# A change to a kernel

A Trainium2 kernel in Tile. Each change is traced through the code before it is run; then its result is given, and at the end why.

## The inputs

From the reference program:

~~~python
kernel_name = 'mk_gps_d1_gnn_r16_e137e6'
~~~

The reference program's inputs, by name, type and shape:

~~~text
x: float32 [625, 512]
src: int32 [10625]
dst: int32 [10625]
edge_attr_512: float32 [10625, 512]
L0_gnn_path_coeffs: float32 [64]
L0_gnn_path_indices: int32 [64, 3]
L0_mix_W_qkv: float32 [512, 1536]
L0_mix_random_matrix: float32 [64, 32]
L0_mix_W_out: float32 [512, 512]
L0_mix_b_out: float32 [512]
L0_ffn_Wr: float32 [512, 64]
L0_ffn_sWg: float32 [2, 512, 512]
L0_ffn_sWu: float32 [2, 512, 512]
L0_ffn_sWd: float32 [2, 512, 512]
L0_ffn_Wg: float32 [64, 512, 512]
L0_ffn_Wu: float32 [64, 512, 512]
L0_ffn_Wd: float32 [64, 512, 512]
~~~

## The kernel

This version passes the check below.

~~~python
from contextlib import ExitStack
import concourse.bass as bass
import concourse.tile as tile
from concourse import mybir
from concourse.masks import make_identity
from concourse._compat import with_exitstack
F32 = mybir.dt.float32
BF16 = mybir.dt.bfloat16
I32 = mybir.dt.int32
AF = mybir.ActivationFunctionType
ALU = mybir.AluOpType
AX = mybir.AxisListType
PSUM = bass.MemoryType.PSUM
DRAM = bass.MemoryType.DRAM
DVE, SPE = mybir.EngineType.DVE, mybir.EngineType.SP
N, D, E = 625, 512, 10625
TN, NT = 125, 5
TE, NTE = 128, 84
FULL = (NTE - 1) * TE
NPATH, NSEG, U = 64, 16, 32
WT = 2
NW = NTE // WT
T = 8
GROUPS = [(0, 4)] + [(t, T) for t in range(4, NTE, T)]
NG = len(GROUPS)
PB = 8
NX, K = 64, 6
NSTAT = 6
CLASSES = ((17, 125), (29, 96), (54, 64), (64, 32))
EPS = 1e-5
def slots_of(place):
    return next(c for p, c in CLASSES if place < p)
def node_tiles(g):
    t0, nt = GROUPS[g]
    lo = int(N * TE * t0 / E) - 20
    hi = int(N * TE * (t0 + nt) / E) + 20
    return [q for q in range(NT) if lo < (q + 1) * TN and hi >= q * TN]
@with_exitstack
def tile_gps(ctx: ExitStack, tc: tile.TileContext, x, src, dst, ea, pc, pi, wqkv, rmat, wout, bout,
             wr, swg, swu, swd, wg, wu, wd, out, dbg=None):
    nc = tc.nc
    const = ctx.enter_context(tc.tile_pool(name="const", bufs=1))
    keep = ctx.enter_context(tc.tile_pool(name="keep", bufs=1))
    dram = ctx.enter_context(tc.tile_pool(name="dram", bufs=1, space=DRAM))
    pre = ExitStack()
    gnn = pre.enter_context(tc.tile_pool(name="gnn", bufs=2))
    work = pre.enter_context(tc.tile_pool(name="work", bufs=2))
    psR = pre.enter_context(tc.tile_pool(name="psR", bufs=2, space=PSUM))
    psT = pre.enter_context(tc.tile_pool(name="psT", bufs=3, space=PSUM))
    psA = pre.enter_context(tc.tile_pool(name="psA", bufs=2, space=PSUM))
    ps1 = pre.enter_context(tc.tile_pool(name="ps1", bufs=1, space=PSUM))
    attc = ExitStack()
    wrc = ctx.enter_context(ExitStack())
    def tp(shape, name="tp"):
        return psT.tile(shape, F32, tag="tp", name=name)
    xn_d = dram.tile([N, D], F32, name="xn_d")
    hx_d = dram.tile([N, D + NX], F32, name="hx_d")
    eps = const.tile([128, 1], F32, name="eps")
    nc.vector.memset(eps, EPS)
    ei = gnn.tile([NTE, 2, TE], I32, tag="st_t", name="ei", bufs=1)
    nc.vector.memset(ei[:, 0, :], 0)
    nc.vector.memset(ei[:, 1, :], -1)
    warm = const.tile([128, 1], F32, name="warm")
    nc.scalar.activation(warm, eps, AF.Sqrt)
    xb = keep.tile([TN, NT, D], F32, name="xb")
    xr = x.rearrange("(q p) d -> p q d", p=TN)
    for k, s in enumerate((src, dst)):
        nc.scalar.dma_start(ei[:NTE - 1, k, :], s[0:FULL].rearrange("(t p) -> t p", p=TE))
        nc.scalar.dma_start(ei[NTE - 1:NTE, k, 0:E - FULL], s[FULL:E].rearrange("(o p) -> o p", o=1))
    for q in range(NT):
        nc.sync.dma_start(xb[:, q, :], xr[:, q, :])
    pint = const.tile([1, 3 * NPATH], I32, name="pint")
    nc.sync.dma_start(pint, pi.rearrange("(o p) k -> o (p k)", o=1))
    ident = const.tile([128, 128], F32, name="ident")
    make_identity(nc, ident)
    iot = const.tile([128, N], F32, name="iot")
    nc.gpsimd.iota(iot, pattern=[[1, N]], base=0, channel_multiplier=0, allow_small_or_imprecise_dtypes=True)
    row_i = const.tile([128, 1], I32, name="row_i")
    nc.gpsimd.iota(row_i, pattern=[[0, 1]], base=0, channel_multiplier=1)
    ones = const.tile([128, 128], F32, name="ones")
    nc.vector.memset(ones, 1.0)
    lohi = const.tile([128, 2, NTE], F32, name="lohi")
    for g, (t0, nt) in enumerate(GROUPS):
        qs = node_tiles(g)
        nc.gpsimd.memset(lohi[:, 0, t0:t0 + nt], float(qs[0] * TN))
        nc.gpsimd.memset(lohi[:, 1, t0:t0 + nt], float((qs[-1] + 1) * TN))
    ef = gnn.tile([NTE, 2, TE], F32, tag="ot_t", name="ef", bufs=1)
    nc.vector.tensor_copy(ef, ei)
    t = tp([128, 2, NTE])
    for k in range(2):
        nc.tensor.transpose(t[:, k, :], ef[:, k, :], ident[:NTE, :NTE])
    srcT = const.tile([128, NTE], I32, name="srcT")
    nc.vector.tensor_copy(srcT, t[:, 0, :])
    dstT = const.tile([128, NTE], F32, name="dstT")
    nc.vector.tensor_copy(dstT, t[:, 1, :])
    t = tp([128, NW])
    nc.tensor.matmul(t, ones[0:1, :], dstT[0:1, 0:NTE:WT], start=True, stop=True)
    mv = const.tile([TN, NT, 2], F32, name="mv")
    rs = const.tile([TN, NT], F32, name="rs")
    def stats(q):
        st = work.tile([TN, 6], F32, name="st")
        nc.vector.bn_stats(st, xb[:, q, :])
        nc.vector.bn_aggr(mv[:, q, :], st)
        nc.scalar.activation(rs[:, q:q + 1], mv[:, q, 1:2], AF.Sqrt, bias=eps[:TN, :])
    def normed(dst_ap, q):
        nc.vector.reciprocal(rs[:, q:q + 1], rs[:, q:q + 1])
        nc.vector.tensor_scalar(dst_ap, xb[:, q, :], mv[:, q, 0:1], rs[:, q:q + 1], op0=ALU.subtract, op1=ALU.mult)
    xns = []
    for q in range(NT):
        stats(q)
    for q in range(NT):
        if q == 0:
            xn_all = gnn.tile([128, T, D], F32, tag="x1_t", name="xn_all")
        xn = xn_all[:TN, q, :]
        xns.append(xn)
        normed(xn, q)
        nc.sync.dma_start(xn_d[q * TN:(q + 1) * TN, :], xn)
    base = const.tile([128, NW], F32, name="base")
    nc.vector.tensor_copy(base, t)
    rel = const.tile([128, NW, WT], F32, name="rel")
    nc.vector.tensor_tensor(rel, dstT.rearrange("p (w r) -> p w r", r=WT),
                            base.unsqueeze(2).to_broadcast([128, NW, WT]), op=ALU.subtract)
    relf = rel.rearrange("p w r -> p (w r)")
    bad = const.tile([128, NTE], F32, name="bad")
    nc.vector.tensor_tensor(bad, dstT, lohi[:, 0, :], op=ALU.is_lt)
    bad2 = const.tile([128, NTE], F32, name="bad2")
    nc.vector.tensor_tensor(bad2, dstT, lohi[:, 1, :], op=ALU.is_ge)
    nc.vector.tensor_tensor(bad, bad, bad2, op=ALU.add)
    nc.vector.scalar_tensor_tensor(bad, relf, 0.0, bad, op0=ALU.is_lt, op1=ALU.add)
    nc.vector.scalar_tensor_tensor(bad, relf, float(U), bad, op0=ALU.is_ge, op1=ALU.add)
    nbad = const.tile([128, 1], F32, name="nbad")
    nc.vector.tensor_reduce(nbad, bad[:, 0:NTE - 1], axis=AX.X, op=ALU.add)
    nc.vector.tensor_tensor(nbad[0:E - FULL], nbad[0:E - FULL], bad[0:E - FULL, NTE - 1:NTE], op=ALU.add)
    t = tp([128, 1])
    nc.tensor.matmul(t, ones, nbad, start=True, stop=True)
    slow = const.tile([128, 1], F32, name="slow")
    nc.vector.tensor_single_scalar(slow, t, 0.0, op=ALU.is_gt)
    slow_i = const.tile([1, 1], I32, name="slow_i")
    nc.vector.tensor_copy(slow_i, slow[0:1, :])
    off = const.tile([1, 3 * NPATH], I32, name="off")
    nc.vector.tensor_single_scalar(off, pint, 5, op=ALU.logical_shift_left)
    ea_t, x1_t = {}, {}
    def load_ea(g):
        t0, nt = GROUPS[g]
        a = gnn.tile([128, T, D], F32, name="ea_t")
        ea_t[g] = a
        nf = nt if t0 + nt < NTE else nt - 1
        nc.sync.dma_start(a[:, 0:nf, :], ea[t0 * TE:(t0 + nf) * TE, :].rearrange("(t p) d -> p t d", p=TE))
        if nf < nt:
            nc.gpsimd.memset(a[:, nf, :], 0.0)
            nc.sync.dma_start(a[0:E - FULL, nf, :], ea[FULL:E, :])
    def load_x1(g):
        t0, nt = GROUPS[g]
        b = gnn.tile([128, T, D], F32, name="x1_t")
        x1_t[g] = b
        for i in range(nt):
            nc.gpsimd.indirect_dma_start(out=b[:, i, :], out_offset=None, in_=xn_d,
                                         in_offset=bass.IndirectOffsetOnAxis(ap=srcT[:, t0 + i:t0 + i + 1], axis=0))
    def path_regs(b):
        _, regs = nc.values_load_multi_w_load_instructions(
            off[0:1, 3 * PB * b:3 * PB * (b + 1)], engines=[DVE], min_val=0, max_val=480,
            skip_runtime_bounds_check_because="path indices name one of 16 segments")
        return regs
    pcol = const.tile([128, 3], I32, name="pcol")
    ccol = const.tile([128, 1], F32, name="ccol")
    rr = const.tile([128, 64], F32, name="rr")
    nc.gpsimd.memset(rr, 0.0)
    bo = const.tile([1, D], F32, name="bo")
    wr_s = const.tile([128, 4, NX], F32, name="wr_s")
    wps = const.tile([128, NSEG, 2], F32, name="wps")
    def small_loads():
        for h in range(2):
            nc.sync.dma_start(pcol[h * 64:(h + 1) * 64, :], pi)
            nc.sync.dma_start(ccol[h * 64:(h + 1) * 64, :], pc.rearrange("(p o) -> p o", o=1))
            nc.sync.dma_start(rr[h * 64:(h + 1) * 64, h * 32:(h + 1) * 32], rmat)
        nc.sync.dma_start(bo, bout.rearrange("(o d) -> o d", o=1))
        nc.sync.dma_start(wr_s, wr.rearrange("(k p) e -> p k e", p=128))
    row = const.tile([128, 1], F32, name="row")
    r32 = const.tile([128, 2], F32, name="r32")
    blk4 = const.tile([128, 4], F32, name="blk4")
    nodeid = const.tile([128, NG], F32, name="nodeid")
    tri = const.tile([TN, TN], BF16, name="tri")
    shift = const.tile([TN, TN], BF16, name="shift")
    stay = const.tile([NX, 1], F32, name="stay")
    mov = const.tile([NX, 1], F32, name="mov")
    onesb = const.tile([TN, TN], BF16, name="onesb")
    twosb = const.tile([TN, TN], BF16, name="twosb")
    def constants_1():
        nc.vector.tensor_copy(row, row_i)
        r32_i = const.tile([128, 2], I32, name="r32_i")
        nc.vector.tensor_single_scalar(r32_i[:, 0:1], row_i, 31, op=ALU.bitwise_and)
        nc.vector.tensor_single_scalar(r32_i[:, 1:2], row_i, 5, op=ALU.arith_shift_right)
        nc.vector.tensor_copy(r32, r32_i)
        nc.vector.tensor_scalar(blk4, iot[:, 0:4], r32[:, 1:2], None, op0=ALU.is_equal)
    def constants_2():
        for g, (t0, nt) in enumerate(GROUPS):
            nw = nt // WT
            tmp = work.tile([128, 4], F32, name="tmp4")
            nc.vector.tensor_tensor(tmp[:, :nw], base[:, t0 // WT:t0 // WT + nw], blk4[:, :nw], op=ALU.mult)
            nc.vector.tensor_reduce(nodeid[:, g:g + 1], tmp[:, :nw], axis=AX.X, op=ALU.add)
        nc.vector.tensor_scalar(nodeid, nodeid, r32[:, 0:1], None, op0=ALU.add)
        pf = const.tile([128, 3], F32, name="pf")
        nc.vector.tensor_copy(pf, pcol)
        nc.vector.memset(wps, 0.0)
        for h in range(2):
            s = slice(h * 64, (h + 1) * 64)
            nc.vector.tensor_scalar(wps[s, :, h], iot[s, 0:NSEG], pf[s, 2:3], ccol[s, :], op0=ALU.is_equal,
                                    op1=ALU.mult)
        nc.vector.tensor_scalar(tri, iot[:TN, 0:TN], row[:TN, :], None, op0=ALU.is_gt)
        nc.vector.tensor_scalar(shift, ident[:TN, :TN], -1024.0, None, op0=ALU.mult)
        nc.vector.tensor_single_scalar(mov, row[:NX, :], float(NSTAT), op=ALU.is_ge)
        nc.vector.scalar_tensor_tensor(stay, row[:NX, :], float(NSTAT), row[:NX, :], op0=ALU.is_lt, op1=ALU.mult)
        nc.vector.memset(onesb, 1.0)
        nc.vector.memset(twosb, 2.0)
    masks = keep.tile([TN, NT, NX], BF16, name="masks")
    gates = keep.tile([TN, NT, NX], F32, name="gates")
    slots = keep.tile([TN, NT, NX], I32, name="slots")
    gover = keep.tile([TN, NT, NX], F32, name="gover")
    idx = keep.tile([128, NX], I32, name="idx")
    eid = keep.tile([1, NX], I32, name="eid")
    rank = keep.tile([NX, 1], F32, name="rank")
    ovf_i = keep.tile([1, NX + 1], I32, name="ovf_i")
    wpools, raw_n = {}, [0]
    NA, NB = 2, 11
    def raw(src_ap):
        i = raw_n[0] % (NA + NB)
        raw_n[0] += 1
        w = wpools["A" if i < NA else "B"].tile([128, 4, D], F32, tag="wr", name="wr")
        nc.sync.dma_start(w, src_ap)
        return w
    def expert_id(r, engine):
        ins, vs = nc.values_load_multi_w_load_instructions(
            eid[0:1, r:r + 1], engines=[engine], min_val=0, max_val=NX - 1, bass_reorder=False,
            skip_runtime_bounds_check_because="a permutation of the experts")
        for i in ins:
            tc.keep_in_program_order(i)
        return vs[0]
    def load_expert(r):
        ws = []
        v = expert_id(r, SPE) if r >= NSTAT else None
        for s in (wg, wu, wd):
            if v is None:
                ws.append(raw(s[r].rearrange("(k p) f -> p k f", p=128)))
            else:
                ws.append(raw(s.rearrange("e (k p) f -> p e k f", p=128)[:, bass.ds(v, 1)]
                              .rearrange("p o k f -> p (o k) f")))
        return ws
    wsh = {}
    def load_shared(e):
        wsh[e] = []
        for i, s in enumerate((swg, swu, swd)):
            w = wpools["S"].tile([128, 4, D], F32, tag=f"ws{i}", name=f"ws{i}")
            nc.sync.dma_start(w, s[e].rearrange("(k p) f -> p k f", p=128))
            wsh[e].append(w)
    def by_pair(ap):
        return ap.rearrange("r (s j v) -> r j s v", s=NSEG, v=2)
    def path_sum(src_t, rows, res):
        st = gnn.tile([128, 16, 128], F32, name="st_t", bufs=1)
        for j4 in range(4):
            t = tp([128, 4, 128])
            for j in range(4):
                c = (4 * j4 + j) * 128
                nc.tensor.transpose(t[:, j, :rows], src_t[:rows, c:c + 128], ident[:rows, :rows])
            nc.scalar.copy(st[:, 4 * j4:4 * j4 + 4, :rows], t[:, :, :rows])
            yield 430
        t = tp([128, 4, 128])
        for j4 in range(4):
            for j in range(4):
                nc.tensor.matmul(t[32 * j:32 * j + 32, j4, :rows], wps, st[:, 4 * j4 + j, :rows], start=True,
                                 stop=True)
        ot = gnn.tile([128, 4, 128], F32, name="ot_t", bufs=1)
        nc.scalar.copy(ot[:, :, :rows], t[:, :, :rows])
        yield 1100
        t = tp([128, 4, 128])
        for j4 in range(4):
            nc.tensor.transpose(t[:rows, j4, :], ot[:, j4, :rows], ident)
        res.append(t[:rows].rearrange("r a (b s v) -> r (a b) s v", s=NSEG, v=2))
        yield 430
    def slow_path(sp):
        acc = sp.tile([TN, NT, NPATH * U], F32, name="slow_acc")
        nc.vector.memset(acc, 0.0)
        xe = sp.tile([128, 2, D], F32, name="slow_x")
        nc.vector.memset(xe, 0.0)
        ix = sp.tile([128, 1], I32, name="slow_ix")
        dc = sp.tile([128, 1], F32, name="slow_dc")
        def tile_of_edges(tt, n):
            nc.sync.dma_start(xe[0:n, 1, :], ea[bass.ds(tt * TE, n), :])
            nc.vector.tensor_copy(ix, srcT[:, bass.ds(tt, 1)])
            nc.vector.tensor_copy(dc, dstT[:, bass.ds(tt, 1)])
            nc.gpsimd.indirect_dma_start(out=xe[:, 0, :], out_offset=None, in_=xn_d,
                                         in_offset=bass.IndirectOffsetOnAxis(ap=ix[:, 0:1], axis=0))
            pt = gnn.tile([128, NPATH, U], F32, tag="pt", name="slow_p")
            for b in range(NPATH // PB):
                regs = path_regs(b)
                for p in range(PB):
                    nc.vector.tensor_tensor(pt[:, b * PB + p, :], xe[:, 0, bass.ds(regs[3 * p], U)],
                                            xe[:, 1, bass.ds(regs[3 * p + 1], U)], op=ALU.mult)
            for q in range(NT):
                s = gnn.tile([128, TN], F32, tag="sel", name="slow_s")
                nc.vector.tensor_scalar(s, iot[:, q * TN:(q + 1) * TN], dc, None, op0=ALU.is_equal)
                for c in range(4):
                    t = tp([TN, D])
                    nc.tensor.matmul(t, s, pt[:, 16 * c:16 * c + 16, :].rearrange("p a u -> p (a u)"), start=True,
                                     stop=True)
                    a = acc[:, q, :].rearrange("r (u p) -> r u p", p=NPATH)[:, :, 16 * c:16 * c + 16]
                    nc.vector.tensor_tensor(a, t.rearrange("r (p u) -> r u p", u=U), a, op=ALU.add)
        with tc.For_i(0, NTE - 1, 1) as tt:
            tile_of_edges(tt, TE)
        nc.vector.memset(xe[:, 1, :], 0.0)
        tile_of_edges(NTE - 1, E - FULL)
        nc.vector.tensor_copy(row, row_i)
        for q in range(NT):
            res = []
            for _ in path_sum(acc[:, q, :], TN, res):
                pass
            nc.vector.tensor_tensor(by_pair(xb[:, q, :]), res[0], by_pair(xb[:, q, :]), op=ALU.add)
    watt = {}
    CH = ((0, 500), (500, 125))
    def load_watt(part, engine):
        w = att.tile([128, 4, D], F32, tag="watt", bufs=2, name=f"watt{part}")
        watt[part] = w
        if part == 3:
            engine.dma_start(w, wout.rearrange("(k p) c -> p k c", p=128))
        else:
            engine.dma_start(w, wqkv[:, part * D:(part + 1) * D].rearrange("(k p) c -> p k c", p=128))
    def feature_map(part, dst_t):
        w = watt[part]
        for mm in range(2):
            ys = []
            for m in (2 * mm, 2 * mm + 1):
                y = att.tile([128, N], F32, tag="yT", bufs=2, name="yT")
                ys.append(y)
                for a, n in CH:
                    t = tp([128, 512])
                    for k in range(4):
                        nc.tensor.matmul(t[:, :n], w[:, k, m * 128:(m + 1) * 128], xnT[:, k, a:a + n],
                                         start=(k == 0), stop=(k == 3))
                        if k == 1 and n > 128:
                            yield 1670
                    nc.scalar.copy(y[:, a:a + n], t[:, :n])
                    yield 860 if n < 128 else 1670
            for a, n in CH:
                t = tp([128, 512])
                for j in range(2):
                    nc.tensor.matmul(t[j * 64:(j + 1) * 64, :n], rr, ys[j][:, a:a + n], start=True, stop=True)
                ex = att.tile([128, 512], F32, tag="ex", name="ex", bufs=2)
                nc.scalar.activation(ex[:, :n], t[:, :n], AF.Relu, scale=-1.0)
                nc.scalar.activation(ex[:, :n], ex[:, :n], AF.Exp, scale=-1.0)
                yield 300 if n < 128 else 1000
                nc.vector.scalar_tensor_tensor(dst_t[:, mm, a:a + n], t[:, :n], 0.0, ex[:, :n], op0=ALU.max,
                                               op1=ALU.add)
    def attention():
        fT = att.tile([128, 2, N], F32, tag="fT", bufs=1, name="kfT")
        yield from feature_map(1, fT)
        load_watt(0, nc.sync)
        kf = att.tile([TN, NT, 256], F32, name="kf")
        for mm in range(2):
            for qs in ((0, 1, 2, 3), (4,)):
                t = tp([TN, 4, 128])
                for i, q in enumerate(qs):
                    nc.tensor.transpose(t[:, i, :], fT[:, mm, q * TN:(q + 1) * TN], ident)
                nc.scalar.copy(kf[:, qs[0]:qs[0] + len(qs), mm * 128:(mm + 1) * 128], t[:, :len(qs), :])
            yield 600
        kvs = []
        for mm in range(2):
            va = att.tile([TN, NT, 257], F32, name="va")
            nc.gpsimd.memset(va[:, :, 256:257], 1.0)
            for q in range(NT):
                t = tp([TN, 256])
                for k in range(4):
                    nc.tensor.matmul(t, xnT[:, k, q * TN:(q + 1) * TN], watt[2][:, k, mm * 256:(mm + 1) * 256],
                                     start=(k == 0), stop=(k == 3))
                nc.scalar.copy(va[:, q, 0:256], t)
                yield 1730
            t = tp([128, 257])
            for q in range(NT):
                nc.tensor.matmul(t, kf[:, q, mm * 128:(mm + 1) * 128], va[:, q, :], start=(q == 0),
                                 stop=(q == NT - 1))
            yield 2150
            kv = att.tile([128, 260], F32, name=f"kv{mm}")
            kvs.append(kv)
            nc.vector.tensor_tensor(kv[:, 0:256].rearrange("p (h f) -> p h f", h=4),
                                    t[:, 0:256].rearrange("p (h f) -> p h f", h=4),
                                    blk4.unsqueeze(2).to_broadcast([128, 4, 64]), op=ALU.mult)
            nc.vector.tensor_scalar(kv[:, 256:260], blk4, t[:, 256:257], None, op0=ALU.mult)
        load_watt(3, nc.sync)
        fT = att.tile([128, 2, N], F32, tag="fT", bufs=1, name="qfT")
        yield from feature_map(0, fT)
        for q in range(NT):
            z = att.tile([TN, D], F32, tag="yT", name="z", bufs=2)
            for mm in range(2):
                t = tp([TN, 260])
                nc.tensor.matmul(t, fT[:, mm, q * TN:(q + 1) * TN], kvs[mm], start=True, stop=True)
                yield 440
                rz = work.tile([TN, 4], F32, name="rz")
                nc.vector.tensor_scalar(rz, t[:, 256:260], 1e-6, None, op0=ALU.add)
                nc.vector.reciprocal(rz, rz)
                for h in range(4):
                    nc.scalar.activation(z[:, mm * 256 + h * 64:mm * 256 + (h + 1) * 64], t[:, h * 64:(h + 1) * 64],
                                         AF.Copy, scale=rz[:, h:h + 1])
            yield 0
            t = tp([128, 4, TN])
            for k in range(4):
                nc.tensor.transpose(t[:, k, :], z[:, k * 128:(k + 1) * 128], ident[:TN, :TN])
            zT = att.tile([128, 4, TN], F32, tag="ex", name="zT", bufs=2)
            nc.scalar.copy(zT, t)
            yield 430
            t = tp([TN, D])
            for k in range(4):
                nc.tensor.matmul(t, zT[:, k, :], watt[3][:, k, :], start=(k == 0), stop=False)
                if k == 1:
                    yield 1720
            nc.tensor.matmul(t, ones[0:1, :TN], bo, start=False, stop=True)
            yield 2570
            nc.vector.tensor_tensor(xb[:, q, :], t, xb[:, q, :], op=ALU.add)
            mixed.add(q)
        done.add("att")
    tab = ps1.tile([32, NX, 4, 2], F32, name="tab")
    zrow = const.tile([1, 512], BF16, name="zrow")
    def router(q):
        hx = work.tile([TN, D + NX], F32, tag="hx", name="hx", bufs=1)
        stats(q)
        nc.sync.dma_start(out[q * TN:(q + 1) * TN, :], xb[:, q, :])
        yield 0
        normed(hx[:, 0:D], q)
        yield 0
        t = tp([128, 4, TN])
        for k in range(4):
            nc.tensor.transpose(t[:, k, :], hx[:, k * 128:(k + 1) * 128], ident[:TN, :TN])
        hT = work.tile([128, 4, TN], F32, tag="hT", name="hT", bufs=1)
        nc.scalar.copy(hT, t)
        yield 430
        t = tp([TN, NX])
        for k in range(4):
            nc.tensor.matmul(t, hT[:, k, :], wr_s[:, k, :], start=(k == 0), stop=(k == 3))
        m8 = work.tile([TN, 8], F32, name="m8")
        nc.vector.max(m8, t)
        ng = work.tile([TN, 2], F32, name="ng")
        nc.vector.tensor_scalar(ng[:, 0:1], m8[:, 0:1], -1.0, None, op0=ALU.mult)
        pr = work.tile([TN, NX], F32, name="pr", bufs=1)
        nc.scalar.activation(pr, t, AF.Exp, bias=ng[:, 0:1])
        nc.vector.memset(m8[:, K:8], 3e38)
        mr = work.tile([TN, NX], F32, name="mr", bufs=1)
        nc.vector.match_replace(mr, m8, t, -3e38)
        nc.vector.tensor_single_scalar(masks[:, q, :], mr, -3e38, op=ALU.is_equal)
        yield 900
        nc.vector.tensor_tensor(pr, pr, masks[:, q, :], op=ALU.mult)
        nc.vector.tensor_reduce(ng[:, 1:2], pr, axis=AX.X, op=ALU.add)
        nc.vector.reciprocal(ng[:, 1:2], ng[:, 1:2])
        gt = hx[:, D:D + NX]
        nc.vector.tensor_scalar(gt, pr, ng[:, 1:2], None, op0=ALU.mult)
        nc.sync.dma_start(hx_d[q * TN:(q + 1) * TN, :], hx)
        nc.scalar.copy(gates[:, q, :], gt)
        t = tp([TN, 2, NX])
        last = q == NT - 1
        for r in range(q):
            nc.tensor.matmul(t[:, 0, :], onesb, masks[:, r, :], start=(r == 0), stop=False)
        if not last:
            nc.tensor.matmul(t[:, 0, :], shift, masks[:, q, :], start=(q == 0), stop=False)
        nc.tensor.matmul(t[:, 0, :], tri, masks[:, q, :], start=False, stop=True)
        if last:
            for r in range(NT):
                nc.tensor.matmul(t[:, 1, :], onesb if r == q else twosb, masks[:, r, :], start=(r == 0),
                                 stop=(r == NT - 1))
        yield 400
        pos = slots[:, q, :]
        if not last:
            nc.vector.tensor_scalar(pos, t[:, 0, :], 1024.0, None, op0=ALU.add)
        else:
            rk = work.tile([TN, NX], F32, name="rk", bufs=1)
            nc.vector.tensor_copy(rk, t[:, 0, :])
            alt = work.tile([TN, NX], F32, name="alt", bufs=1)
            nc.vector.tensor_scalar(alt, t[:, 1, :], row[:TN, :], None, op0=ALU.add)
            nc.vector.scalar_tensor_tensor(alt, rk, -2.0, alt, op0=ALU.mult, op1=ALU.add)
            nc.vector.scalar_tensor_tensor(alt, masks[:, q, :], 0.0, alt, op0=ALU.is_equal, op1=ALU.mult)
            nc.vector.tensor_tensor(pos, alt, rk, op=ALU.add)
        ab = work.tile([TN, 2, NX], I32, name="ab", bufs=1)
        nc.vector.tensor_single_scalar(ab[:, 0, :], pos, 31, op=ALU.bitwise_and)
        nc.vector.tensor_single_scalar(ab[:, 1, :], pos, 5, op=ALU.arith_shift_right)
        oa = work.tile([TN, NX, 32], BF16, name="oa", bufs=1)
        nc.vector.tensor_tensor(oa, iot[:TN, None, 0:32].to_broadcast([TN, NX, 32]),
                                ab[:, 0, :].unsqueeze(2).to_broadcast([TN, NX, 32]), op=ALU.is_equal)
        bq = work.tile([TN, NX, 4], BF16, name="bq", bufs=1)
        nc.vector.tensor_tensor(bq, iot[:TN, None, 0:4].to_broadcast([TN, NX, 4]),
                                ab[:, 1, :].unsqueeze(2).to_broadcast([TN, NX, 4]), op=ALU.is_equal)
        vq = work.tile([TN, NX, 4, 2], BF16, name="vq", bufs=1)
        nc.scalar.activation(vq[:, :, :, 0], bq, AF.Copy, scale=row[:TN, :])
        nc.scalar.activation(vq[:, :, :, 1], bq, AF.Copy, scale=float(q))
        yield 0
        if q == 0:
            nc.tensor.matmul(tab.rearrange("p e s v -> p (e s v)"), zrow[:, 0:32], zrow, start=True, stop=False)
        for e in range(NX):
            nc.tensor.matmul(tab[:, e, :, :], oa[:, e, :], vq[:, e, :, :], start=False,
                             stop=(q == NT - 1 and e == NX - 1))
        yield 1700
        done.add(("router", q))
    acc, added, mixed, done = {}, set(), set(), set()
    last_g = {q: max(g for g in range(NG) if q in node_tiles(g)) for q in range(NT)}
    first_g = {q: min(g for g in range(NG) if q in node_tiles(g)) for q in range(NT)}
    def group_tail(g, rsb, rows):
        qs = node_tiles(g)
        sel = {}
        for q in qs:
            s = gnn.tile([128, TN], F32, name="sel")
            sel[q] = s
            nc.vector.tensor_scalar(s[:rows, :], iot[:rows, q * TN:(q + 1) * TN], nodeid[:rows, g:g + 1], None,
                                    op0=ALU.is_equal)
        res = []
        yield from path_sum(rsb, rows, res)
        r2 = gnn.tile([128, D], F32, name="r2_t", bufs=1)
        nc.scalar.copy(by_pair(r2[:rows, :]), res[0])
        yield 0
        for q in qs:
            if g == first_g[q]:
                acc[q] = psA.tile([TN, D], F32, tag="acc", name=f"acc{q}")
            nc.tensor.matmul(acc[q], sel[q][:rows, :], r2[:rows, :], start=(g == first_g[q]), stop=(g == last_g[q]))
            yield 860
        for q in qs:
            if g == last_g[q]:
                nc.vector.tensor_tensor(xb[:, q, :], acc[q], xb[:, q, :], op=ALU.add)
                added.add(q)
    shared_done = set()
    def shared_early(e, q):
        sp = wpools["P"]
        xg = sp.tile([TN, D], F32, name="sx")
        nc.gpsimd.dma_start(xg, hx_d[q * TN:(q + 1) * TN, 0:D])
        yield 0
        yield 0
        t = tp([128, 4, TN])
        for k in range(4):
            nc.tensor.transpose(t[:, k, :], xg[:, k * 128:(k + 1) * 128], ident[:TN, :TN])
        xT = sp.tile([128, 4, TN], F32, name="sxT")
        nc.scalar.copy(xT, t)
        yield 430
        s = sp.tile([TN, D], F32, name="ss")
        for i in range(2):
            t = tp([TN, D])
            for k in range(4):
                nc.tensor.matmul(t, xT[:, k, :], wsh[e][i][:, k, :], start=(k == 0), stop=(k == 3))
                if k % 2:
                    yield 1720
            if i == 0:
                nc.scalar.activation(s, t, AF.Silu)
            else:
                nc.vector.tensor_tensor(s, t, s, op=ALU.mult)
        yield 0
        t = tp([128, 4, TN])
        for k in range(4):
            nc.tensor.transpose(t[:, k, :], s[:, k * 128:(k + 1) * 128], ident[:TN, :TN])
        yT = sp.tile([128, 4, TN], F32, tag="sxT", name="syT")
        nc.scalar.copy(yT, t)
        yield 430
        t = tp([TN, D])
        for k in range(4):
            nc.tensor.matmul(t, yT[:, k, :], wsh[e][2][:, k, :], start=(k == 0), stop=(k == 3))
            if k == 1:
                yield 1720
        os = sp.tile([TN, D], F32, tag="ss", name="sos")
        nc.vector.tensor_tensor(os, t, xg, op=ALU.add)
        nc.gpsimd.dma_start(out[q * TN:(q + 1) * TN, :], os, accum_op=ALU.add)
        yield 1720
        shared_done.add((e, q))
    tails, routers, slowly = [], [], []
    routed, early, shq = [0], {}, [0]
    def feed():
        q = routed[0]
        if q < NT and q in added and q in mixed and not routers:
            routers.append(router(q))
            routed[0] += 1
        if not slowly and "att" in done and wsh and shq[0] < NT and ("router", shq[0]) in done:
            slowly.append(shared_early(0, shq[0]))
            shq[0] += 1
    def step(gens):
        while gens:
            try:
                return next(gens[0])
            except StopIteration:
                gens.pop(0)
                feed()
        return None
    def pump(credit):
        feed()
        for gens in (tails, routers):
            c = step(gens)
            if c is not None:
                credit -= c
        while credit > 0:
            c = step(slowly)
            if c is None:
                break
            credit -= max(c, 200)
        feed()
        return min(credit, 0)
    def prefetch():
        if "att" not in done:
            return
        if "A" not in wpools:
            attc.close()
            for n, b in (("S", 1), ("A", NA), ("P", 1)):
                wpools[n] = wrc.enter_context(tc.tile_pool(name="wp" + n, bufs=b, side="right", reuse_waits="tile"))
            load_shared(0)
    load_ea(0)
    slow_v = nc.values_load(slow_i[0:1, 0:1], min_val=0, max_val=1)
    with tc.If(slow_v > 0):
        with tc.tile_pool(name="slow", bufs=1, side="right") as sp:
            constants_1()
            small_loads()
            constants_2()
            slow_path(sp)
    att = attc.enter_context(tc.tile_pool(name="att", bufs=1, side="right", reuse_waits="tile"))
    load_x1(0)
    load_watt(1, nc.sync)
    nc.vector.tensor_scalar(slow, slow, -4096.0, None, op0=ALU.mult)
    nc.vector.tensor_scalar(relf, relf, slow, None, op0=ALU.add)
    xnT = att.tile([128, 4, N], F32, name="xnT")
    for q in range(NT):
        t = tp([128, 4, TN])
        for k in range(4):
            nc.tensor.transpose(t[:, k, :], xns[q][:, k * 128:(k + 1) * 128], ident[:TN, :TN])
        nc.scalar.copy(xnT[:, :, q * TN:(q + 1) * TN], t)
    small_loads()
    nc.vector.memset(zrow, 0.0)
    constants_1()
    load_ea(1)
    load_watt(2, nc.sync)
    load_x1(1)
    slowly.append(attention())
    constants_2()
    debt = 0
    for g, (t0, nt) in enumerate(GROUPS):
        nw = nt // WT
        rows = 32 * nw
        dh = gnn.tile([128, T, 32], F32, name="dh")
        nc.vector.tensor_tensor(dh[:, :nt, :], iot[:, None, 0:32].to_broadcast([128, nt, 32]),
                                relf[:, t0:t0 + nt].unsqueeze(2).to_broadcast([128, nt, 32]), op=ALU.is_equal)
        rsb = gnn.tile([128, NPATH * U], F32, name="rsb", bufs=1)
        for b in range(NPATH // PB):
            regs = path_regs(b)
            pt = gnn.tile([128, T, PB, U], F32, name="pt")
            for p in range(PB):
                nc.vector.tensor_tensor(pt[:, :nt, p, :], x1_t[g][:, :nt, bass.ds(regs[3 * p], U)],
                                        ea_t[g][:, :nt, bass.ds(regs[3 * p + 1], U)], op=ALU.mult)
            if b % 2 == 0:
                ra = psR.tile([128, D], F32, name="ra")
            c0 = (b % 2) * PB * U
            for r in range(WT):
                for j in range(nw):
                    nc.tensor.matmul(ra[32 * j:32 * j + 32, c0:c0 + PB * U], dh[:, WT * j + r, :],
                                     pt[:, WT * j + r, :, :].rearrange("p a u -> p (a u)"), start=(r == 0),
                                     stop=(r == WT - 1))
            if b % 2 == 1:
                nc.scalar.copy(rsb.rearrange("r (u p) -> r u p", p=NPATH)[:rows, :, (b // 2) * 16:(b // 2 + 1) * 16],
                               ra[:rows, :].rearrange("r (p u) -> r u p", u=U))
            debt = pump(debt + (2300 if nt == T else 1200))
        if g + 2 < NG:
            load_ea(g + 2)
            load_x1(g + 2)
        prefetch()
        tails.append(group_tail(g, rsb, rows))
    while tails or routers or routed[0] < NT:
        pump(1200)
        prefetch()
    t = tp([NX, NX + 1])
    for r in range(NT):
        nc.tensor.matmul(t[:, 0:NX], onesb[:, 0:NX], masks[:, r, :], start=(r == 0), stop=(r == NT - 1))
    for r in range(NT):
        nc.tensor.matmul(t[:, NX:NX + 1], masks[:, r, :], onesb[:, 0:1], start=(r == 0), stop=(r == NT - 1))
    key = work.tile([NX, NX + 1], F32, name="key", bufs=1)
    nc.vector.scalar_tensor_tensor(key[:, 0:NX], t[:, 0:NX], float(NX), iot[:NX, 0:NX], op0=ALU.mult,
                                   op1=ALU.subtract)
    nc.vector.scalar_tensor_tensor(key[:, NX:NX + 1], t[:, NX:NX + 1], float(NX), row[:NX, :], op0=ALU.mult,
                                   op1=ALU.subtract)
    cmp_ = work.tile([NX, NX], F32, name="cmp_", bufs=1)
    nc.vector.tensor_scalar(cmp_[:, NSTAT:], key[:, NSTAT:NX], key[:, NX:NX + 1], None, op0=ALU.is_gt)
    nc.vector.tensor_reduce(rank, cmp_[:, NSTAT:], axis=AX.X, op=ALU.add)
    nc.vector.tensor_scalar(rank, rank, float(NSTAT), mov, op0=ALU.add, op1=ALU.mult)
    nc.vector.tensor_tensor(rank, rank, stay, op=ALU.add)
    perm = work.tile([NX, NX], F32, name="perm", bufs=1)
    nc.vector.tensor_scalar(perm, iot[:NX, 0:NX], rank, None, op0=ALU.is_equal)
    t = tp([1, NX])
    nc.tensor.matmul(t, row[:NX, :], perm, start=True, stop=True)
    nc.vector.tensor_copy(eid, t)
    tabs = work.tile([32, NX, 4, 2], F32, name="tabs", bufs=1)
    nc.scalar.copy(tabs, tab)
    idx_e = work.tile([128, NX], F32, name="idx_e", bufs=1)
    for sb in range(4):
        nc.vector.scalar_tensor_tensor(idx_e[32 * sb:32 * sb + 32, :], tabs[:, :, sb, 1], float(TN),
                                       tabs[:, :, sb, 0], op0=ALU.mult, op1=ALU.add)
    t = tp([NX, 128])
    nc.tensor.transpose(t, idx_e, ident)
    idx_t = work.tile([NX, 128], F32, name="idx_t", bufs=1)
    nc.scalar.copy(idx_t, t)
    t = tp([128, NX])
    nc.tensor.matmul(t, idx_t, perm, start=True, stop=True)
    nc.vector.tensor_copy(idx, t)
    if dbg:
        nc.sync.dma_start(dbg["xb"].rearrange("(q p) d -> p q d", p=TN), xb)
        nc.sync.dma_start(dbg["idx"], idx)
    while slowly:
        pump(1200)
        prefetch()
    pre.close()
    moe = ctx.enter_context(tc.tile_pool(name="moe", bufs=2, reuse_waits="tile"))
    wpools["B"] = ctx.enter_context(tc.tile_pool(name="wpB", bufs=NB, reuse_waits="tile"))
    psG = ctx.enter_context(tc.tile_pool(name="psG", bufs=4, space=PSUM, reuse_waits="tile"))
    psX = ctx.enter_context(tc.tile_pool(name="psX", bufs=2, space=PSUM, reuse_waits="tile"))
    rest = list(range(NSTAT, NX))
    seq = list(range(NSTAT))
    while rest:
        seq.append(rest.pop(0))
        if rest:
            seq.append(rest.pop())
    sh = [(e, q) for e in range(2) for q in range(NT) if (e, q) not in shared_done]
    items = []
    for i, r in enumerate(seq):
        items.append(("r", r))
        if i >= 3 and (i - 3) % 7 == 0 and sh:
            items.append(("s",) + sh.pop(0))
    items += [("s",) + v for v in sh]
    ni = len(items)
    gathered, wts = {}, dict(early)
    def overflow_gates():
        cp = moe.tile([NX, TN], F32, name="cp", bufs=1)
        nc.vector.memset(cp, float(CLASSES[-1][1]))
        c1 = moe.tile([NX, 1], F32, name="c1", bufs=1)
        for (p, c), (_, below) in zip(CLASSES[:-1], CLASSES[1:]):
            nc.vector.tensor_scalar(c1, rank, float(p), float(c - below), op0=ALU.is_lt, op1=ALU.mult)
            nc.vector.tensor_scalar(cp, cp, c1, None, op0=ALU.add)
        t = psX.tile([128, D], F32, tag="o", name="cap_t")
        nc.tensor.matmul(t[:TN, :NX], cp, ident[:NX, :NX], start=True, stop=True)
        for q in range(NT):
            nc.vector.tensor_copy(gover[:, q, :], slots[:, q, :])
            nc.vector.tensor_tensor(gover[:, q, :], t[:TN, :NX], gover[:, q, :], op=ALU.is_le)
        nc.vector.tensor_tensor(gover, gover, gates, op=ALU.mult)
        t = psX.tile([128, D], F32, tag="o", name="ovf_t")
        for q in range(NT):
            nc.tensor.matmul(t[:1, :NX], ones[:TN, 0:1], gover[:, q, :], start=(q == 0), stop=(q == NT - 1))
        ov = moe.tile([1, NX + 1], F32, name="ov", bufs=1)
        nc.vector.tensor_single_scalar(ov[:, 0:NX], t[:1, :NX], 0.0, op=ALU.is_gt)
        nc.vector.tensor_reduce(ov[:, NX:NX + 1], ov[:, 0:NX], axis=AX.X, op=ALU.max)
        nc.vector.tensor_copy(ovf_i, ov)
    def cap(it):
        return TN if it[0] == "s" else slots_of(it[1])
    def blocks(n):
        return {125: ((0, 125),), 96: ((0, 64), (64, 32)), 64: ((0, 64),), 32: ((0, 32),)}[n]
    def gather(it):
        n = cap(it)
        xg = moe.tile([128, D + NX], F32, name="xg", bufs=6)
        gathered[it] = xg
        if it[0] == "s":
            nc.gpsimd.dma_start(xg[:n, 0:D], hx_d[it[2] * TN:(it[2] + 1) * TN, 0:D])
        else:
            r = it[1]
            nc.gpsimd.indirect_dma_start(out=xg[:n], out_offset=None, in_=hx_d,
                                         in_offset=bass.IndirectOffsetOnAxis(ap=idx[:n, r:r + 1], axis=0))
    def fetch(it):
        if it[0] == "s":
            if it[1] not in wsh:
                load_shared(it[1])
        elif it[1] not in wts:
            wts[it[1]] = load_expert(it[1])
    def weights(it):
        return wsh[it[1]] if it[0] == "s" else wts[it[1]]
    def transposed(src_t, n, name):
        t = psX.tile([128, 4, 128], F32, name="tx")
        for k in range(4):
            nc.tensor.transpose(t[:, k, :n], src_t[:n, k * 128:(k + 1) * 128], ident[:n, :n])
        yT = moe.tile([128, 4, 128], F32, name=name)
        nc.scalar.copy(yT[:, :, :n], t[:, :, :n])
        return yT
    def gate_col(it, dst_ap, s0, n):
        if it[1] < NSTAT:
            nc.vector.tensor_copy(dst_ap, gathered[it][s0:s0 + n, D + it[1]:D + it[1] + 1])
        else:
            nc.vector.tensor_copy(dst_ap, gathered[it][s0:s0 + n, bass.ds(gathered[it, "id"] + D, 1)])
    def up(it, xT):
        w = weights(it)
        if it[0] == "r" and it[1] >= NSTAT:
            gathered[it, "id"] = expert_id(it[1], DVE)
        ys = []
        for s0, n in blocks(cap(it)):
            g = psG.tile([128, D], F32, name="g")
            s = moe.tile([128, D], F32, name="s")
            y = moe.tile([128, D], F32, name="y", bufs=3)
            gc = moe.tile([128, 1], F32, name="gc", bufs=3)
            if n > 64:
                u = psG.tile([128, D], F32, tag="g", name="u")
                for i, t in ((0, g), (1, u)):
                    for k in range(4):
                        nc.tensor.matmul(t[:n], xT[:, k, :n], w[i][:, k, :], start=(k == 0), stop=(k == 3))
                rows, half, cols = slice(0, n), slice(0, n), slice(0, D)
            elif n == 64:
                for k in range(4):
                    for i in range(2):
                        nc.tensor.matmul(g[i * 64:i * 64 + 64], xT[:, k, s0:s0 + n], w[i][:, k, :], start=(k == 0),
                                         stop=(k == 3))
                u, rows, half, cols = g, slice(64, 128), slice(0, 64), slice(0, D)
            else:
                for k in range(4):
                    for i in range(4):
                        nc.tensor.matmul(g[i * 32:i * 32 + 32, 0:256], xT[:, k, s0:s0 + n],
                                         w[i // 2][:, k, (i % 2) * 256:(i % 2) * 256 + 256], start=(k == 0),
                                         stop=(k == 3))
                u, rows, half, cols = g, slice(64, 128), slice(0, 64), slice(0, 256)
            nc.scalar.activation(s[rows, cols], g[half, cols], AF.Silu)
            if it[0] == "s":
                nc.vector.tensor_tensor(y[rows, cols], u[rows, cols], s[rows, cols], op=ALU.mult)
            else:
                gate_col(it, gc[rows.start:rows.start + n], s0, n)
                if n == 32:
                    gate_col(it, gc[96:128], s0, n)
                nc.vector.scalar_tensor_tensor(y[rows, cols], u[rows, cols], gc[rows], s[rows, cols], op0=ALU.mult,
                                               op1=ALU.mult)
            ys.append(y)
        return ys
    def up_transposed(it, ys):
        t = psX.tile([128, 4, 128], F32, name="tx")
        yT = moe.tile([128, 4, 128], F32, name="yT")
        for (s0, n), y in zip(blocks(cap(it)), ys):
            if n > 32:
                p0 = 0 if n > 64 else 64
                for k in range(4):
                    nc.tensor.transpose(t[:, k, s0:s0 + n], y[p0:p0 + n, k * 128:(k + 1) * 128],
                                        ident[p0:p0 + n, p0:p0 + n])
                nc.scalar.copy(yT[:, :, s0:s0 + n], t[:, :, s0:s0 + n])
            else:
                tv = t.rearrange("p k c -> p (k c)")[:, 4 * s0:4 * s0 + 128].rearrange("p (k h c) -> p k h c", h=2, c=32) \
                    if s0 == 0 else None
                if tv is None:
                    t = psX.tile([128, 4, 128], F32, tag="tx", name="tx2")
                    tv = t.rearrange("p k c -> p (k c)")[:, 0:128].rearrange("p (k h c) -> p k h c", h=2, c=32)
                for k in range(2):
                    nc.tensor.transpose(tv[:, k, :, :].rearrange("p h c -> p (h c)"), y[64:128, k * 128:(k + 1) * 128],
                                        ident[64:128, 64:128])
                nc.scalar.copy(yT[:, :, s0:s0 + n].rearrange("p (h k) c -> p k h c", h=2), tv)
        return yT
    def down(it, yT):
        n_all = cap(it)
        w = weights(it)[2]
        os = moe.tile([128, D], F32, name="os")
        for s0, n in blocks(n_all):
            o = psX.tile([128, D], F32, name="o")
            if n > 64:
                for k in range(4):
                    nc.tensor.matmul(o[:n], yT[:, k, :n], w[:, k, :], start=(k == 0), stop=(k == 3))
                if it[0] == "s" and it[1] == 0:
                    nc.vector.tensor_tensor(os[:n], o[:n], gathered[it][:n, 0:D], op=ALU.add)
                else:
                    nc.scalar.copy(os[:n], o[:n])
            else:
                m = 128 // n
                c = D // m
                for k in range(4):
                    for i in range(m):
                        nc.tensor.matmul(o[i * n:(i + 1) * n, 0:c], yT[:, k, s0:s0 + n], w[:, k, i * c:(i + 1) * c],
                                         start=(k == 0), stop=(k == 3))
                for i in range(m):
                    eng = nc.scalar.copy if i % 2 else nc.vector.tensor_copy
                    eng(os[s0:s0 + n, i * c:(i + 1) * c], o[i * n:(i + 1) * n, 0:c])
        if it[0] == "s":
            nc.gpsimd.dma_start(out[it[2] * TN:(it[2] + 1) * TN, :], os[:n_all], accum_op=ALU.add)
        else:
            r = it[1]
            nc.gpsimd.indirect_dma_start(out=out,
                                         out_offset=bass.IndirectOffsetOnAxis(ap=idx[:n_all, r:r + 1], axis=0),
                                         in_=os[:n_all], in_offset=None, compute_op=ALU.add)
    AHEAD_G, AHEAD_W = 4, 6
    for i in range(min(AHEAD_G, ni)):
        gather(items[i])
    for i in range(min(AHEAD_W, ni)):
        fetch(items[i])
    xTs, ys = {}, {}
    for i in range(2):
        xTs[i] = transposed(gathered[items[i]], cap(items[i]), "xT")
    for i, it in enumerate(items):
        y = up(it, xTs.pop(i))
        if i + AHEAD_G < ni:
            gather(items[i + AHEAD_G])
        if i + AHEAD_W < ni:
            fetch(items[i + AHEAD_W])
        if i:
            down(items[i - 1], ys.pop(i - 1))
        if i + 2 < ni:
            xTs[i + 2] = transposed(gathered[items[i + 2]], cap(items[i + 2]), "xT")
        ys[i] = up_transposed(it, y)
        if i == 2:
            overflow_gates()
    down(items[-1], ys.pop(ni - 1))
    any_v = nc.values_load(ovf_i[0:1, NX:NX + 1], min_val=0, max_val=1)
    with tc.If(any_v > 0):
        with tc.For_i(0, NX, 1) as e:
            e_v = nc.values_load(ovf_i[0:1, bass.ds(e, 1)], min_val=0, max_val=1)
            with tc.If(e_v > 0):
                w = []
                for i, s in enumerate((wg, wu, wd)):
                    w.append(wpools["S"].tile([128, 4, D], F32, tag=f"ws{i}", name=f"wo{i}"))
                    nc.sync.dma_start(w[i], s.rearrange("e (k p) f -> p e k f", p=128)[:, bass.ds(e, 1)]
                                      .rearrange("p o k f -> p (o k) f"))
                for q in range(NT):
                    xg = moe.tile([128, D + NX], F32, name="xg", bufs=6)
                    nc.sync.dma_start(xg[:TN], hx_d[q * TN:(q + 1) * TN, :])
                    xT = transposed(xg, TN, "xT")
                    g = psG.tile([128, D], F32, name="g")
                    u = psG.tile([128, D], F32, tag="g", name="u")
                    for i, t in ((0, g), (1, u)):
                        for k in range(4):
                            nc.tensor.matmul(t[:TN], xT[:, k, :TN], w[i][:, k, :], start=(k == 0), stop=(k == 3))
                    s = moe.tile([128, D], F32, name="s")
                    y = moe.tile([128, D], F32, name="y", bufs=3)
                    gc = moe.tile([128, 1], F32, name="gc", bufs=3)
                    nc.scalar.activation(s[:TN], g[:TN], AF.Silu)
                    nc.vector.tensor_copy(gc[:TN], gover[:, q, bass.ds(e, 1)])
                    nc.vector.scalar_tensor_tensor(y[:TN], u[:TN], gc[:TN], s[:TN], op0=ALU.mult, op1=ALU.mult)
                    yT = transposed(y, TN, "yT")
                    o = psX.tile([128, D], F32, name="o")
                    for k in range(4):
                        nc.tensor.matmul(o[:TN], yT[:, k, :TN], w[2][:, k, :], start=(k == 0), stop=(k == 3))
                    os = moe.tile([128, D], F32, name="os")
                    nc.scalar.copy(os[:TN], o[:TN])
                    nc.gpsimd.dma_start(out[q * TN:(q + 1) * TN, :], os[:TN], accum_op=ALU.add)
_INS = ['x', 'src', 'dst', 'edge_attr_512', 'L0_gnn_path_coeffs', 'L0_gnn_path_indices', 'L0_mix_W_qkv',
        'L0_mix_random_matrix', 'L0_mix_W_out', 'L0_mix_b_out', 'L0_ffn_Wr', 'L0_ffn_sWg', 'L0_ffn_sWu',
        'L0_ffn_sWd', 'L0_ffn_Wg', 'L0_ffn_Wu', 'L0_ffn_Wd']
_OUTS = [((N, D), 'float32')]
def kernel(**inputs):
    import numpy as _np
    import concourse.bacc as _bacc
    from concourse.bass_utils import run_bass_kernel_spmd as _run
    nc = _bacc.Bacc("TRN2", target_bir_lowering=False, num_devices=1)
    arrays, args = {}, []
    for name in _INS:
        a = _np.ascontiguousarray(inputs[name])
        arrays[f"in_{name}_dram"] = a
        args.append(nc.dram_tensor(f"in_{name}_dram", a.shape, mybir.dt.from_np(a.dtype), kind="ExternalInput").ap())
    for i, (shape, dtype) in enumerate(_OUTS):
        dt = mybir.dt.from_np(_np.dtype(dtype))
        args.append(nc.dram_tensor(f"out_{i}_dram", shape, dt, kind="ExternalOutput").ap())
    with tile.TileContext(nc) as tc:
        tile_gps(tc, *args)
    r = _run(nc, [arrays], core_ids=[0])
    return r.results[0]["out_0_dram"]
~~~

## The check

Each version is built for the chip and then run in the instruction-level simulator with its race detector on. The run must end, and the outputs must be finite and agree with the reference within bounds. A version can fail by a data race, a semaphore race, a deadlock, NaN or inf, wrong values, a read of memory that it has not written, or a refusal by the build. The simulator fills memory that was never written with NaN and refuses most reads of bytes that still belong to an earlier tile. Tile gives a tile its slot at its first write; tiles of one tag take their slots in the order in which the code first writes them, while other ready work may be reordered; a deadlock over slots is found when the kernel is built.

## Change 1, to the kernel above

~~~diff
--- before.py
+++ after.py
@@ -51,6 +51,8 @@
     ps1 = pre.enter_context(tc.tile_pool(name="ps1", bufs=1, space=PSUM))
     attc = ExitStack()
     wrc = ctx.enter_context(ExitStack())
+    ordered = ExitStack()
+    ordered.enter_context(tc.manual_schedule(engines={mybir.EngineType.PE, DVE, mybir.EngineType.Activation}))
     def tp(shape, name="tp"):
         return psT.tile(shape, F32, tag="tp", name=name)
     xn_d = dram.tile([N, D], F32, name="xn_d")
@@ -700,6 +702,7 @@
         pump(1200)
         prefetch()
     pre.close()
+    ordered.close()
     moe = ctx.enter_context(tc.tile_pool(name="moe", bufs=2, reuse_waits="tile"))
     wpools["B"] = ctx.enter_context(tc.tile_pool(name="wpB", bufs=NB, reuse_waits="tile"))
     psG = ctx.enter_context(tc.tile_pool(name="psG", bufs=4, space=PSUM, reuse_waits="tile"))
~~~

### Trace

1. The diff, hunk by hunk.
 - Hunk 1: creates `ordered`, an ExitStack, and enters `tc.manual_schedule(engines={PE, DVE, Activation})` before any instruction is traced. No tile, tag, bank, shape or index changes.
 - Hunk 2: `ordered.close()` right after `pre.close()`. The scope covers the whole GNN, attention and router phase and not the MoE phase.

2. Meaning of the call. The body of `manual_schedule` is not printed. Its name and its `engines` argument read as: on these engines the traced order is the issue order. Before, ready work could move past a blocked instruction. The question is which code orders relied on that. The `nc.sync` DMA queue and Pool are outside the set.

3. Operands: `mybir.EngineType.PE` and `.Activation` follow the pattern of `DVE, SPE = mybir.EngineType.DVE, ...`, and `DVE` is already defined. `ordered` is closed once, on a straight path. Nothing fails here.

4. Suspicion: does `sel` (tag `sel`, 2 buffers) need three tiles at once? A full group spans int(7.53·8), about 60 nodes, plus 40 of margin, so about 100. That is less than `TN` = 125, so `node_tiles` gives at most 2. Two slots suffice, and tails run one at a time through `gens[0]`. Closed.

5. Suspicion: does `tp` (tag `tp`, 3 buffers) overflow in code order by itself? At a yield each of tails, routers and slowly holds at most one tile. Each reads its own tile before taking the next: the router finishes `match_replace` before its next `tp`, and `feature_map` does its `scalar_tensor_tensor` before the next chunk. Two held plus one new is 3. Alone, this fits.

6. Suspicion: `rsb = gnn.tile([128, NPATH * U], F32, name="rsb", bufs=1)`. Its first write is the `nc.scalar.copy(rsb.rearrange(...` at b=1. The readers of the preceding rsb are the transposes of `path_sum`, one j4 per tail step. `tails.append(group_tail(g, rsb, rows))` comes after group g, so tail 0 runs inside the pumps of group 1.
 - g=1, b=0 pump: the tail takes j4=0 of rsb(0).
 - g=1, b=1: ACT traces the first write of rsb(1), before that trip's pump. Transposes j4=1, 2, 3 of rsb(0) are still to come in code order.
 So this ACT copy waits for PE instructions that stand later in the text. Under free scheduling, later ACT copies could pass it. In order on ACT, they cannot.

7. Does PE still reach j4=3 with ACT stopped? Credits of group 0 (+1200 per trip), with attention yielding 1670, 1670, 860, 1670, 1670, 860, 1000, 300, leave debts -470, -940, -600, -1070, -1540, -340, 0, -100. Group 1 (+2300 per trip):
 - b=0: 2200-430=1770. Attention resumes (its held tile is read), takes the m=2 500-column chunk, 1670 then 1670: debt -1570. Its `y` copy precedes the rsb copy on ACT, so its slot frees.
 - b=1: the rsb(1) copy blocks ACT. Pump 730: tail j4=1 takes a `tp` tile (slot 1), leaving 300; attention's 125-column chunk takes a second (slot 2), debt -560. Both are freed by `nc.scalar.copy` instructions traced after the blocked one.
 - b=2: PE writes the second `ra`, which fits psR's 2 buffers. Pump 1740: tail j4=2 takes slot 3, leaving 1310; attention's m=3 first chunk asks for a fourth `tp` tile. All three slots wait on ACT.
 - b=3: j4=3 would be transposed, but PE stands at that fourth tile.

8. The cycle: ACT's rsb(1) copy waits for the release of rsb(0), which needs PE's j4=3 transposes. PE, in order, is stopped earlier at attention's tile, which needs a `tp` slot. All slots need ACT copies (`st` or `y`) that stand behind the rsb(1) copy. The Trainium skill states that ACT is strict FIFO and that PE's matmuls start and complete in program order, so the chip offers no way round an emitted order.

9. Remaining places. The routers' one-buffer work tiles are used by one generator at a time. After `pre.close()` the scope ends. No operand or written byte changes in the code, and Tile still adds the waits that the data needs, so races, NaN or wrong values have no source here. The later groups repeat the rsb pattern.

10. Forecast: the slot cycle in group 1 is fixed by the traced order, on every schedule that obeys it, and the build should find it as a deadlock. The remaining doubt is the unseen definition of `manual_schedule`.

Verdict before the run: it deadlocks (chance of passing: 7 in 100).

### Result

The version deadlocked.

~~~text
DeadlockException: Deadlock detected!
Tile va_3474 (needed by I-3475, InstMemset from kernel.py::369) is waiting for a slot of tag 'va' (without tag= or offset=, a tile's tag is its name) of pool 'att' (bufs=1); all of that tag's slots are held by va_2953.
Tile watt0_2863 (needed by I-2864, InstDMACopy from kernel.py::327) is waiting for a slot of tag 'watt' of pool 'att' (bufs=2); all of that tag's slots are held by watt1_1668, watt2_1720.
Tile ea_t_3036 (needed by I-3037, InstDMACopy from kernel.py::150) is waiting for a slot of tag 'ea_t' (without tag= or offset=, a tile's tag is its name) of pool 'gnn' (bufs=2); all of that tag's slots are held by ea_t_1718, ea_t_2339.
Tile x1_t_3038 (needed by I-3041, InstDMACopy from kernel.py::159) is waiting for a slot of tag 'x1_t' (without tag= or offset=, a tile's tag is its name) of pool 'gnn' (bufs=2); all of that tag's slots are held by x1_t_1722, x1_t_2341.
Tile rsb_2368 (needed by I-2519, InstTensorCopy from kernel.py::654) is waiting for a slot of tag 'rsb' (without tag= or offset=, a tile's tag is its name) of pool 'gnn' (bufs=1); all of that tag's slots are held by rsb_1794.
Tile tp_2606 (needed by I-2607, InstMatmult from kernel.py::338) is waiting for a slot of tag 'tp' (without tag= or offset=, a tile's tag is its name) of pool 'psT' (bufs=3); all of that tag's slots are held by tp_2520, tp_2526, tp_2599.
Tile pt_2832 (needed by I-2833, InstTensorTensor from kernel.py::643) is waiting for a slot of tag 'pt' (without tag= or offset=, a tile's tag is its name) of pool 'gnn' (bufs=2); all of that tag's slots are held by pt_2658, pt_2734.
If the tiles on a line above must be live at the same time, raise bufs= for their tag or give some of them another tag.
  line 941, in kernel: with tile.TileContext(nc) as tc:
~~~

## Trying a fix

Step 6 found it: `rsb_2368`, wanted by I-2519 at line 654, waits for `rsb_1794`, while `tp_2606` at line 338 holds PE behind `tp_2520`, `tp_2526` and `tp_2599`. The previous tail's last three transpose steps must precede that copy in code order.

~~~diff
--- before.py
+++ after.py
@@ -651,4 +651,7 @@
                                      pt[:, WT * j + r, :, :].rearrange("p a u -> p (a u)"), start=(r == 0),
                                      stop=(r == WT - 1))
+            if b == 1:
+                for _ in range(3):
+                    debt -= step(tails) or 0
             if b % 2 == 1:
                 nc.scalar.copy(rsb.rearrange("r (u p) -> r u p", p=NPATH)[:rows, :, (b // 2) * 16:(b // 2 + 1) * 16],
~~~

The b=0 pump takes j4=0 and the new steps take j4=1, 2 and 3, so every reader of the old `rsb` precedes the copy. Eleven steps a group cover a tail's nine yields, so no lag builds up. No tile is added, and `tp` still needs at most three. Charging `debt` shifts the attention interleaving. The remaining risk is a hidden fault in later ordered code or at the scope's end. Chance of passing: 84 in 100.

The patched version passed the check.

The run confirms that taking the three transpose steps before the copy cures the fault; the patched version was not run on a chip. "must precede that copy" holds only while `rsb` has one buffer and `tp` has too few slots for PE to reach j4=3 while ACT waits. The patch gives up spreading those steps over the trips b=1 to 3 and, by charging `debt`, shifts attention's work. No run isolates that charge or tests the step count without it. The printed code shows no second place to mend.

## Why change 1 failed

The rule: where engines keep traced order, a first write into a reused slot may wait only for readers that can run without any instruction held behind that write. Here it comes from `bufs=1` on `rsb` together with a tail that reads the old tile inside the next group's pumps. In the original kernel the same lines were safe because later ready ACT copies could pass the blocked copy and free the `tp` slots that PE needed to reach j4=3.

On a chip. The build stops while the instructions are being ordered, so no program exists and nothing reaches a chip.

The trace in hindsight. Steps 6 to 8 decided it, and they hold. Recounting gives the same debts: -100 after group 0, -1570 after b=0, -560 after b=1, and 1310 left in b=2 when attention asks for a fourth `tp` tile.

Step 2 rested on the unprinted `manual_schedule`; the result supports its reading that traced order binds these engines, which was the doubt left in step 10. The patched version passes with both schedule hunks kept and `rsb` still at one buffer, so reading the old tile before the copy is enough.

To carry over. When a change pins engines to traced order, check each reused slot whose next first write is traced before the last reads of the tile that held it, as when a generator drains that tile later. Then count the other slots that the pinned engines need before reaching those reads.
